# A change to a kernel

A Trainium2 kernel in raw Bass. Each change is traced through the code before it is run; then its result is given, and at the end why.

## The inputs

The reference program's inputs, by name, type and shape:

~~~text
L0_attn_x: float32 [4, 2048, 256]
L0_attn_Wq: float32 [256, 256]
L0_attn_Wk: float32 [256, 256]
L0_attn_Wv: float32 [256, 256]
L0_attn_Wb: float32 [16, 256]
L0_attn_Wo: float32 [256, 256]
L0_attn_conv_q: float32 [256, 4]
L0_attn_conv_k: float32 [256, 4]
L0_attn_conv_v: float32 [256, 4]
L0_attn_o_norm_w: float32 [16]
L0_ffn_gate_w: float32 [32, 256]
L0_ffn_gate_bias: float32 [32]
L0_ffn_expert_gate: float32 [32, 128, 256]
L0_ffn_expert_up: float32 [32, 128, 256]
L0_ffn_expert_down: float32 [32, 256, 128]
L0_ffn_shared_gate: float32 [256, 256]
L0_ffn_shared_up: float32 [256, 256]
L0_ffn_shared_down: float32 [256, 256]
L1_attn_A_log: float32 [16]
L1_attn_B: float32 [16, 256]
L1_attn_C: float32 [256, 16]
L1_attn_D: float32 [256]
L1_attn_W_delta: float32 [256, 256]
L1_attn_b_delta: float32 [256]
L1_ffn_weight: float32 [256, 256]
L1_ffn_bias: float32 [256]
~~~

## The kernel

This version passes the check below. Parts that the changes do not touch are left out, as marked.

~~~python
import concourse.bass as bass
from concourse import mybir
from contextlib import ExitStack
B, D, H, HD = 4, 256, 16, 16
P = 128
G = D // P
TB = 128
CH = 32
NC = TB // CH
N = B * TB
KC = 4
HIST = KC - 1
E, EG, TOPG, TOPK, SCALING = 32, 4, 2, 8, 2.5
EI = 128
SHARED = 2
NS = 16
QB = 32
TILE = 256
EW = 2 * G * EI + D
F32, I32 = mybir.dt.float32, mybir.dt.int32
ALU, ACT, AX = mybir.AluOpType, mybir.ActivationFunctionType, mybir.AxisListType
# ... lines 22 to 30 left out
        self.sem, self.n = sem, 0
    def did(self, instruction):
        instruction.then_inc(self.sem, 1)
        self.n += 1
    def wait(self, engine, back=0):
        engine.wait_ge(self.sem, self.n - back)
def stages(j, NB):
    on = {s: j + ahead for s, ahead in (("A", 2), ("B", 1), ("C", 0), ("P", -1)) if 0 <= j + ahead < NB}
    if "P" in on and (on["P"] + 1) % (NB // 2) == 0:
        on["H"] = on["P"] // (NB // 2)
    return on
def x_places(NB):
    places, used = {}, [0] * X_BANKS
    for j in range(-2, NB + 1):
        on = stages(j, NB)
        for stage, name in X_ORDER:
            if stage in on:
                bank = sum(used) % X_BANKS
# ... lines 49 to 57 stand in the diff
    HB = NB // HALVES
    CAP = B * T // HALVES + TILE
    NTH = B * T // HALVES * TOPK // TILE + E - 1
    NT = HALVES * NTH
    NQ = -(-NTH // P)
    ROWS = E * CAP + E * TILE
    xs = [nc.dram_tensor(f"scr_xs{h}", [ROWS, D], F32, kind="Internal").ap() for h in range(HALVES)]
    ys = nc.dram_tensor("scr_ys", [NT * TILE, D], F32, kind="Internal").ap()
    x1s = nc.dram_tensor("scr_x1", [NB, P, NC * D], F32, kind="Internal").ap()
    places, x_used = x_places(NB)
    with ExitStack() as ctx:
        first = ctx.enter_context(ExitStack())
        def sb(name, shape, dt=F32):
            return ctx.enter_context(nc.sbuf_tensor(name, shape, dt))
        def sb1(name, shape, dt=F32):
            return first.enter_context(nc.sbuf_tensor(name, shape, dt))
        def sem(name):
            return ctx.enter_context(nc.semaphore(name))
        identity = sb("identity", [P, P])
        w_quant = sb("w_quant", [P, G, D])
        one_col = sb("one_col", [P, 1])
        zero_col = sb("zero_col", [P, 1])
# ... lines 80 to 84 left out
        wsel = sb("wsel", [P, NB, NC, TOPK])
        idx = sb("idx", [P, 2, NC, TOPK], I32)
        idx_y = sb("idx_y", [P, NB, NC, TOPK], I32)
        pos8 = sb("pos8", [P, NB, NC, TOPK])
        steps_y = sb("steps_y", [P, HALVES, E])
        oh2 = sb("oh2", [P, NC, TOPK, E])
        sum2 = sb("sum2", [P, NC, TOPK])
        ones_all = sb("ones_all", [P, P])
        macc = sb("macc", [P, NC + 1, E])
        ecap1 = sb("ecap1", [P, E])
        tile_no = sb("tile_no", [P, NQ])
        tab = sb("tab", [P, HALVES, P], I32)
        ztab = sb("ztab", [P, HALVES, E], I32)
        cnt = sb("cnt", [P, E])
        cnt_i = sb("cnt_i", [P, E], I32)
        ntile = sb("ntile", [P, E])
        t_incl = sb("t_incl", [P, E])
        cmp_t = sb("cmp_t", [P, NQ, E])
        mul_t = sb("mul_t", [P, NQ, E])
        tab_f = sb("tab_f", [P, 2, 4])
        zeros = sb("zeros", [P, 2 * D])
        w_delta = sb("w_delta", [P, G, D])
        w_bs = sb("w_bs", [P, G, 2 * NS])
        w_cs = sb("w_cs", [P, D])
        d_diag = sb("d_diag", [P, G, P])
        bias_row = sb("bias_row", [1, D])
        ones_mean = sb("ones_mean", [P, 2 * NS])
        b_delta = sb("b_delta", [P, G])
        qs = sb("qs", [P, NC * D // QB, 3])
# ... lines 114 to 131 stand in the diff
        sq = sb1("sq", [P, 2 * G, N])
        xn = sq[:, 0:G, :].rearrange("p g (c d) -> p (g c) d", d=D)
        xT = sq[:, G:2 * G, :]
        raw = sb1("raw", [P, 3 * G, B, HIST + TB])
        conv = sb1("conv", [P, 3 * G, N])
        beta = sb1("beta", [P, G, N])
        nq = sb1("nq", [P, 2, 2, G, N])
        kne = sb1("kne", [P, 2, G, N])
        kt = sb1("kt", [P, 2, G, NC, B, 2 * HD])
        bv = sb1("bv", [P, 2, G, NC, B, 2 * HD])
        a_c = sb1("a_c", [P, CH, 2 * H])
        tu = sb1("tu", [P, 2, CH, CH])
        tmp = sb1("tmp", [P, 2 * 240])
        tt = sb1("tt", [P, 2, CH, 2 * H])
        pt = sb1("pt", [P, 2, NC, H, CH])
        r_sb = sb1("r_sb", [P, D])
        u_sb = sb1("u_sb", [P, D])
        s_sb = sb1("s_sb", [P, G, B, 2 * HD])
        o = sb1("o", [P, 2, G, NC, B, 2 * HD])
# ... lines 151 to 154 left out
        xT1 = sb1("xT1", [P, G, N])
        silu_s = sb1("silu_s", [P, N])
        h_s = sb1("h_s", [P, SHARED, N])
# ... lines 158 to 173 left out
        oh1 = sq_o[:].rearrange("p (c k e) -> p c k e", c=NC, k=TOPK)
# ... lines 175 to 177 left out
        wr = sb("wr", [P, NW, EW])
        xT2 = sb("xT2", [P, 2, G, TILE])
        sg2 = sb("sg2", [P, 2, TILE])
        h2 = sb("h2", [P, 2, TILE])
        y2 = sb("y2", [P, NY, 2, D])
        NG = 6
        yg = sb("yg", [P, NG, TOPK, D])
# ... lines 185 to 200 left out
        ps = ctx.enter_context(nc.psum_tensor("ps", [P, 8, 512], F32))
# ... lines 202 to 211 left out
        s_init = sem("s_init")
# ... lines 213 to 266 left out
        s_x3 = [sem(f"s_x3{n}") for n in range(3)]
        s_yg = [sem(f"s_yg{n}") for n in range(NG)]
        s_comb = sem("s_comb")
        s_3t = sem("s_3t")
        s_3te = sem("s_3te")
        s_dp = sem("s_dp")
        s_spi = sem("s_spi")
        s_sp = sem("s_sp")
        s_bx = sem("s_bx")
        s_da = sem("s_da")
        s_hs = sem("s_hs")
        s_y = sem("s_y")
        s_yadd = sem("s_yadd")
        s_qt = sem("s_qt")
        s_qte = sem("s_qte")
        s_q = sem("s_q")
        s_fin = sem("s_fin")
        s_store = sem("s_store")
        s_d3, s_dq = sem("s_d3"), sem("s_dq")
# ... lines 286 to 295 stand in the diff
        def filled(engine, name, i):
            bank, use = places[name, i]
            engine.wait_ge(s_xf[bank], use + 1)
            return bank
        def emptied(engine, name, i):
            bank, use = places[name, i]
            engine.wait_ge(s_xe[bank], use + 1)
        def quad(b):
            return slice(32 * b, 32 * b + 32)
        def by_quadrant(dram, sbuf):
            for b in range(B):
                yield dram[b].rearrange("(c t) d -> t c d", t=CH), sbuf[quad(b)]
        @block.sync
        def _(sp):
            for dst, src in constants:
                sp.dma_start(dst, src).then_inc(s_const, 16)
            def load_x(i):
                if i:
                    sp.wait_ge(s_xn["pre"], i)
# ... lines 315 to 328 left out
            for h in range(HALVES):
                for n in range(E):
                    sp.dma_start(xs[h][E * CAP + n * TILE:E * CAP + (n + 1) * TILE, :]
                                 .rearrange("(p r) d -> p (r d)", r=2), zeros[:]).then_inc(s_zero, 16)
            def clear_ends(h):
                sp.wait_ge(s_ztab, h + 1)
                for e in range(E):
                    at = sp.value_load(ztab[0:1, h, e:e + 1], min_val=0, max_val=ROWS - TILE)
                    sp.dma_start(xs[h][bass.ds(at, TILE), :].rearrange("(p r) d -> p (r d)", r=2), zeros[:])\
# ... lines 338 to 347 left out
            sp.wait_ge(s_tab, HALVES)
            sp.wait_ge(s_zero, 16 * 2 * HALVES * E)
            for n in range(2):
                sp.wait_ge(s_scat[n], 16 * NC * TOPK * NB // 2)
            for i in range(NT):
                h, n = i // NTH, i % NTH
                at = sp.value_load(tab[n // P:n // P + 1, h, n % P:n % P + 1], min_val=0, max_val=ROWS - TILE)
                if i >= NX:
                    sp.wait_ge(s_2t, i - NX + 1)
                sp.dma_start(xt[:, i % NX].rearrange("p r d -> p (r d)"),
                             xs[h][bass.ds(at, TILE), :].rearrange("(p r) d -> p (r d)", r=2))\
# ... lines 359 to 363 left out
                sp.dma_start(wr[:, i % NW, :], wexp[bass.ds(e, 1), :, :].rearrange("o p w -> p (o w)"))\
# ... lines 365 to 381 left out
        def _(pool):
            for i in range(NB):
                pool.wait_ge(s_idx, i + 1)
                for c in range(NC):
                    for k in range(TOPK):
# ... lines 387 to 389 left out
            for i in range(NT):
                pool.wait_ge(s_2ye, i + 1)
                pool.dma_start(ys[i * TILE:(i + 1) * TILE, :].rearrange("(p r) d -> p (r d)", r=2),
# ... lines 393 to 396 left out
            for i in range(NB):
                for c in range(NC):
# ... lines 399 to 401 left out
                    for k in range(TOPK):
# ... lines 403 to 406 left out
        def _(pe):
            pe.wait_ge(s_const, ALL_CONST)
            pe.wait_ge(s_ready, 1)
            for g in range(G):
                for n in range(G):
                    last = pe.transpose(ps[:, g, n * P:(n + 1) * P],
                                        qa0[:, n * D + g * P:n * D + (g + 1) * P], identity[:])
                last.then_inc(s_wqp, 1)
            pe.wait_ge(s_wq, 2)
            pe.matmul(ps[:, ST, 0:D], identity[:], zeros[:, 0:D], start=True, stop=True)
# ... lines 417 to 423 left out
            def turn_rows(name, i, src):
                for g in range(G):
                    bank = into(f"{name}{g}", i)
                    for c in range(NC):
                        last = pe.transpose(ps[:, bank, c * P:(c + 1) * P], src[:, c, g * P:(g + 1) * P],
                                            identity[:])
                    done(last, bank)
            def pairs(i, c):
# ... lines 432 to 434 left out
                for b in range(B):
                    for e in range(2):
                        for g in range(G):
                            at = slice(c * P + 32 * b, c * P + 32 * b + 32)
                            for q in range(4):
                                last = pe.matmul(ps[quad(q), AP + g, b * 128 + e * 64:b * 128 + e * 64 + 64],
                                                 kne[quad(q), e, g, at], nq[quad(q), i % 2, :, g, at],
                                                 start=True, stop=True)
                last.then_inc(s_ap, 1)
            def from_state(j, c):
# ... lines 445 to 450 left out
                for kind, bank in ((0, RU), (1, QP)):
                    for g in range(G):
                        for b in range(B):
# ... lines 454 to 460 left out
            def solved(j, c):
# ... lines 462 to 464 left out
                for u in range(H):
                    for q in range(4):
                        last = pe.matmul(ps[quad(q), RU, D + u * HD:D + (u + 1) * HD],
                                         tt[quad(q), c // 2, :, (c % 2) * H + u],
                                         r_sb[quad(q), u * HD:(u + 1) * HD], start=True, stop=True)
                last.then_inc(s_tr, 1)
            def to_state(j, c):
# ... lines 472 to 474 left out
                for g in range(G):
                    for b in range(B):
# ... lines 477 to 483 left out
                for u in range(H):
                    for q in range(4):
                        last = pe.matmul(ps[quad(q), QP, D + u * HD:D + (u + 1) * HD],
                                         pt[quad(q), j % 2, c, u, :],
                                         u_sb[quad(q), u * HD:(u + 1) * HD], start=True, stop=True)
# ... lines 489 to 500 left out
            def norms(i, *ns):
                for n in ns:
                    bank = into(f"NORM{n}", i)
                    pe.wait_ge(s_sq, 4 * i + n + 1)
                    done(pe.matmul(ps[:, bank, :], ones_head[:], sq[:, n, :], start=True, stop=True), bank)
            def attention(p):
                pe.wait_ge(s_oT, p + 1)
                for m in range(2):
                    bank = into(f"WO{m}", p)
                    for c in (2 * m, 2 * m + 1):
                        for k in range(G):
                            last = pe.matmul(ps[:, bank, (c % 2) * D:(c % 2 + 1) * D], oT[:, k, c * P:(c + 1) * P],
                                             w_o[:, k, :], start=k == 0, stop=k == G - 1)
                    done(last, bank)
            def logits(p):
                pe.wait_ge(s_xn["route"], p + 1)
                turn_rows("RT", p, xn_r[:, p % 2])
                bank = into("LG", p)
                emptied(pe, "RT0", p)
                emptied(pe, "RT1", p)
                for c in range(NC):
                    for k in range(G):
# ... lines 523 to 532 stand in the diff
                emptied(pe, "SU0", p)
                emptied(pe, "SU1", p)
                for m in range(2):
                    bank = into(f"SD{m}", p)
# ... lines 537 to 543 stand in the diff
                bank = into("RK", p)
                pe.matmul(ps[:, bank, 0:NC * E], before[:], took[:].rearrange("p c e -> p (c e)"),
                          start=True, stop=False)
                done(pe.matmul(ps[:, bank, 0:NC * E], ones_all[:], macc[:, 0:NC, :].rearrange("p c e -> p (c e)"),
                               start=False, stop=True), bank)
            def tables(h):
                bank = into("CN", h)
                done(pe.matmul(ps[:, bank, 0:E], ones_all[:], macc[:, NC, :], start=True, stop=True), bank)
                pe.wait_ge(s_tabf, h + 1)
                bank = into("TB", h)
                done(pe.transpose(ps[0:8, bank, 0:P], tab_f[:].rearrange("p w q -> p (w q)"), identity[:]), bank)
            for j in range(-2, NB + 1):
                on = stages(j, NB)
                a, b_, p = on.get("A"), on.get("B"), on.get("P")
                A, Bs, C, Ps = a is not None, b_ is not None, "C" in on, p is not None
                if C:
                    from_state(j, 0)
                if Bs:
# ... lines 562 to 577 left out
                if Ps:
                    attention(p)
                if C:
                    from_state(j, 1)
                if Bs:
                    pairs(b_, 3)
                if A:
                    project(a, 3, 4)
                if C:
                    solved(j, 1)
                if A:
                    project(a, 5)
                if C:
                    to_state(j, 1)
                if A:
                    project(a, 6, 7)
                if Ps:
                    logits(p)
# ... lines 596 to 608 stand in the diff
                    shared_down(p)
                if A:
                    norms(a, 0, 1)
                if C:
                    from_state(j, 3)
                if A:
                    norms(a, 2, 3)
                if C:
                    solved(j, 3)
                if Ps:
                    ranks(p)
                if C:
                    to_state(j, 3)
                if "H" in on:
                    tables(on["H"])
            for bank in range(2):
                pe.wait_ge(s_xe[bank], x_used[bank])
            def turn_tile(i):
# ... lines 627 to 629 left out
                for k in range(G):
                    for r in range(2):
                        last = pe.transpose(ps[:, i % 2, k * TILE + r * P:k * TILE + (r + 1) * P],
                                            xt[:, i % NX, r, k * P:(k + 1) * P], identity[:])
                last.then_inc(s_2t, 1)
            def up_tile(i):
# ... lines 636 to 639 left out
                for half in range(2):
                    for k in range(G):
                        at = half * G * EI + k * EI
                        last = pe.matmul(ps[:, 2 + i % 2, half * TILE:(half + 1) * TILE], wr[:, i % NW, at:at + EI],
                                         xT2[:, i % 2, k, :], start=k == 0, stop=k == G - 1)
                last.then_inc(s_2g, 1)
            def down_tile(i):
# ... lines 647 to 649 left out
                for r in range(2):
                    last = pe.matmul(ps[:, 4 + i % 2, r * D:(r + 1) * D], h2[:, i % 2, r * P:(r + 1) * P],
                                     wr[:, i % NW, 2 * G * EI:], start=True, stop=True)
                last.then_inc(s_2y, 1)
            pe.wait_ge(s_tab, HALVES)
# ... lines 655 to 663 left out
            def deltas(i):
# ... lines 665 to 667 left out
                for g in range(G):
                    if i:
                        pe.wait_ge(s_3te, 2 * (i - 1) + g + 1)
                    for c in range(NC):
                        last = pe.transpose(ps[:, g, c * P:(c + 1) * P], xa[:, c, g * P:(g + 1) * P], identity[:])
# ... lines 673 to 676 left out
                for g in range(G):
                    for k in range(G):
                        last = pe.matmul(ps[:, 2 + g, :], w_delta[:, k, g * P:(g + 1) * P], xT3[:, k, :],
# ... lines 680 to 683 left out
                for b in range(B):
                    for k in range(G):
                        pe.matmul(ps[quad(b), 4, TB:2 * TB], w_bs[:, k, :],
                                  xT3[:, k, :].rearrange("p (c b t) -> p b c t", c=NC, b=B)[:, b],
                                  start=k == 0, stop=k == G - 1)
            def mean_delta(i):
                pe.wait_ge(s_sp, 4 * (i + 1))
                for b in range(B):
                    for n in range(4):
                        last = pe.matmul(ps[quad(b), 4, 0:TB], ones_mean[:],
                                         sq3[:, n, :].rearrange("p (c b t) -> p b c t", c=NC, b=B)[:, b],
                                         start=n == 0, stop=n == 3)
                last.then_inc(s_bx, 1)
            def skips(i):
# ... lines 698 to 700 left out
                for m in range(2):
                    for c in (2 * m, 2 * m + 1):
                        for k in range(G):
                            at = (c % 2) * D + k * P
                            pe.matmul(ps[:, 5 + m, at:at + P], xT3[:, k, c * P:(c + 1) * P], d_diag[:, k, :],
                                      start=c % 2 == 0 and k == 0, stop=False, skip_group_check=True)
            def outputs(i):
                pe.wait_ge(s_hs, i + 1)
                for m in range(2):
                    for c in (2 * m, 2 * m + 1):
                        for b in range(B):
                            last = pe.matmul(ps[quad(b), 5 + m, (c % 2) * D:(c % 2 + 1) * D],
                                             hs[quad(b), c * CH:(c + 1) * CH], w_cs[quad(b), :],
                                             start=False, stop=True, skip_group_check=True)
                last.then_inc(s_y, 1)
            def quant(i):
                pe.wait_ge(s_xn["quant"], i + 1)
                for g in range(G):
                    bank = (7, 5)[g]
                    for c in range(NC):
                        last = pe.transpose(ps[:, bank, c * P:(c + 1) * P], xq[:, c, g * P:(g + 1) * P], identity[:])
                    last.then_inc(s_qt, 1)
                pe.wait_ge(s_qte, 2 * (i + 1))
                for m in range(2):
                    for c in (2 * m, 2 * m + 1):
# ... lines 726 to 728 left out
                        last = pe.matmul(ps[:, 6 + m, (c % 2) * D:(c % 2 + 1) * D], ones_all[0:1, :], bias_row[0:1, :],
# ... lines 730 to 741 left out
        def _(act):
# ... lines 743 to 745 left out
            def empty(name, i, dst, func=ACT.Copy, **more):
                bank = filled(act, name, i)
                src = ps[:, bank, :]
                if len(dst.shape) == 3:
                    src = src.rearrange("p (c d) -> p c d", c=dst.shape[1])
# ... lines 751 to 756 left out
            def key_halves(i):
# ... lines 758 to 760 left out
                for e in range(2):
                    nc.scalar.activation(kne[:, e], conv[:, G:2 * G, :], ACT.Copy, scale=par[:, e:e + 1])\
# ... lines 763 to 772 left out
            def raws(i, *ns):
                for n in ns:
# ... lines 775 to 779 left out
                    nc.scalar.activation(raw[:, n, :, HIST:].rearrange("p b (c t) -> p c b t", c=NC),
                                         ps[:, bank, :].rearrange("p (c b t) -> p c b t", c=NC, b=B), ACT.Copy)\
# ... lines 782 to 812 left out
            def inverses(p):
                act.wait_ge(s_ored, p + 1)
                nc.scalar.activation(o_rs[:], o_rs[:], ACT.Ln, bias=eps_col[:], scale=1.0 / HD).then_inc(s_oln, 1)
                act.wait_ge(s_oln, p + 1)
                nc.scalar.activation(o_rs[:], o_rs[:], ACT.Exp, scale=-0.5).then_inc(s_orn, 1)
            def halves(name, i, dst):
                for g in range(G):
                    empty(f"{name}{g}", i, dst[:, g, :])
# ... lines 821 to 824 left out
            def gate(p, n):
                if n:
                    emptied(act, f"SU{n - 1}", p)
                empty(f"SG{n}", p, silu_s[:], ACT.Silu)
            act.wait_ge(s_ready, 1)
            for j in range(-2, NB + 1):
                on = stages(j, NB)
                a, b_, p = on.get("A"), on.get("B"), on.get("P")
# ... lines 833 to 839 left out
                if A:
                    halves("XT", a, xT)
# ... lines 842 to 857 left out
                if Ps:
                    halves("RT", p, xT1)
# ... lines 860 to 872 left out
            for i in range(NT):
# ... lines 874 to 876 left out
                nc.scalar.activation(sg2[:, i % 2, :], ps[:, 2 + i % 2, 0:TILE], ACT.Silu).then_inc(s_2s, 1)
# ... lines 878 to 882 left out
            def delta(i):
# ... lines 884 to 888 left out
                for g in range(G):
# ... lines 890 to 892 left out
                    nc.scalar.activation(sq3[:, g, :], ps[:, 2 + g, :], ACT.Abs, bias=b_delta[:, g:g + 1])\
                        .then_inc(s_spi, 1)
                    nc.scalar.activation(sq3[:, 2 + g, :], ps[:, 2 + g, :], ACT.Relu, bias=b_delta[:, g:g + 1])\
# ... lines 896 to 920 left out
        def _(dve):
            V = nc.vector
            sA, sB, sP, sT, s3, sQ, sI = (Steps(s) for s in (s_dA, s_dB, s_dP, s_dT, s_d3, s_dq, s_init))
            def norm_stats(src, ph, st):
# ... lines 925 to 930 left out
                V.tensor_scalar(std[ph][:], mv[ph][:, :, 1], 1e-5, None, ALU.add).then_inc(s_var[ph], 1)
            def normalize(dst, src, ph, i, st):
# ... lines 933 to 935 left out
                for c in range(NC):
                    last = V.tensor_scalar(dst[:, c, :], src[:, c, :], mv[ph][:, c, 0:1],
                                           std[ph][:, c:c + 1], ALU.subtract, ALU.mult)
# ... lines 939 to 941 left out
            def quantize(qa, qb, qc, n, st):
# ... lines 943 to 948 left out
                st.did(V.tensor_reduce(qs[:, 0:n, 0], blk(qb), AX.X, ALU.max))
                st.wait(dve)
                st.did(V.tensor_scalar(qs[:, 0:n, 1], qs[:, 0:n, 0], 1.0 / 7.5, 1e-30, ALU.mult, ALU.max))
# ... lines 952 to 954 left out
                st.did(V.tensor_tensor(blk(qb), blk(qa), per_block(2), ALU.mult))
# ... lines 956 to 958 left out
                st.did(V.tensor_scalar(qc, qc, 1.0, STEP_MAGIC, ALU.max, ALU.mult))
                st.wait(dve)
                st.did(V.tensor_tensor(qa, qb, qc, ALU.add))
                st.wait(dve)
                st.did(V.tensor_tensor(qa, qa, qc, ALU.subtract))
                st.wait(dve)
                st.did(V.tensor_tensor(qb, qa, qb, ALU.subtract))
                st.wait(dve)
                st.did(V.scalar_tensor_tensor(qb, qb, 16 * STEP_MAGIC, qc, ALU.mult, ALU.is_equal))
                st.wait(dve)
                st.did(V.tensor_tensor(qb, qb, qc, ALU.mult))
                st.wait(dve)
                st.did(V.scalar_tensor_tensor(qa, qb, -1.0 / (8 * STEP_MAGIC), qa, ALU.mult, ALU.add))
                st.wait(dve)
                return V.tensor_tensor(blk(qa), blk(qa), per_block(1), ALU.mult)
            V.memset(zeros[:], 0.0).then_inc(s_init, 1)
            sI.n = 1
            sI.did(V.memset(raw[:, :, :, TB:TB + HIST], 0.0))
            sI.did(V.memset(eps_col[:], 1e-6))
            sI.did(V.memset(one_col[:], 1.0))
            sI.did(V.memset(zero_col[:], 0.0))
            sI.did(V.memset(ones_all[:], 1.0))
            sI.did(V.memset(least_col[:], 1e-12))
            sI.did(V.memset(less_col[:], -1e-12))
            sI.did(V.memset(macc[:], 0.0))
            sI.did(V.memset(tab_f[:], 0.0))
# ... lines 985 to 993 stand in the diff
                dve.wait_ge(s_x, 64 * (i + 1))
                norm_stats(x_in, "pre", sA)
            def pre_rows(i):
                normalize(xn, x_in, "pre", i, sA).then_inc(s_xn["pre"], 1)
            def tap(i, n, k):
                if k == 0:
                    emptied(dve, f"PROJ{n}", i)
                else:
                    tapped[n]()
                dst = conv[:, n, :].rearrange("p (c b t) -> p c b t", c=NC, b=B)
                src = raw[:, n, :, k:k + TB].rearrange("p b (c t) -> p c b t", c=NC)
                for c in range(NC):
                    last = V.scalar_tensor_tensor(dst[:, c], src[:, c], conv_w[:, n // G, n % G, k:k + 1], dst[:, c],
                                                  ALU.mult, ALU.add)
                    if c < NC - 1:
                        sA.did(last)
                if k < HIST - 1:
                    sA.did(last)
                    at = sA.n
                    tapped[n] = lambda: dve.wait_ge(s_dA, at)
# ... lines 1014 to 1020 left out
            def products(i):
# ... lines 1022 to 1024 left out
                sA.did(V.scalar_tensor_tensor(nq[:, i % 2, 1], conv[:, 0:G, :], HD ** -0.5, sq[:, 0:G, :],
                                              ALU.mult, ALU.mult))
                V.tensor_tensor(conv[:, G:2 * G, :], conv[:, G:2 * G, :], sq[:, G:2 * G, :], ALU.mult)\
# ... lines 1028 to 1031 left out
                sA.did(V.scalar_tensor_tensor(nq[:, i % 2, 0], conv[:, G:2 * G, :], -1.0, beta[:], ALU.mult, ALU.mult))
                dve.wait_ge(s_silu, 6 * (i + 1))
                V.tensor_tensor(conv[:, 2 * G:3 * G, :], conv[:, 2 * G:3 * G, :], beta[:], ALU.mult)\
# ... lines 1035 to 1042 left out
            def pair_tiles(i, c):
# ... lines 1044 to 1048 left out
                got = ps[:, AP:AP + G, :].rearrange("p g (u k t) -> p (g u) k t", k=2, t=CH)
                sB.did(V.tensor_tensor(a_c[:, :, (c % 2) * H:(c % 2 + 1) * H].rearrange("p t u -> p u t"),
                                       got[:, :, 0, :], m_strict[:].unsqueeze(1).broadcast_to([P, H, CH]), ALU.mult))
                V.tensor_tensor(pt[:, i % 2, c], got[:, :, 1, :], m_incl[:].unsqueeze(1).broadcast_to([P, H, CH]),
                                ALU.mult).then_inc(s_apf, 1)
# ... lines 1054 to 1057 left out
            def solve_diagonal():
                sB.wait(dve)
                flat = tu[:].rearrange("p s i k -> p (s i k)").rearrange("p (s r) -> p s r", s=2)
                sT.did(V.memset(flat[:, :, 0:CH * CH:CH + 1], 1.0))
            def solve(j0, j1):
                for j in range(j0, j1):
                    rows = CH - 1 - j
                    part = tmp[:, 0:2 * rows * j].rearrange("p (s i k) -> p s i k", s=2, k=j)
                    sT.wait(dve)
                    sT.did(V.tensor_tensor(part, tu[:, :, j + 1:, j:j + 1].broadcast_to([P, 2, rows, j]),
                                           tu[:, :, j:j + 1, 0:j].broadcast_to([P, 2, rows, j]), ALU.mult))
                    sT.wait(dve)
                    sT.did(V.tensor_tensor(tu[:, :, j + 1:, 0:j], tu[:, :, j + 1:, 0:j], part, ALU.add))
# ... lines 1071 to 1077 left out
            def right_side(j, c):
# ... lines 1079 to 1081 left out
                V.tensor_tensor(r_sb[:].rearrange("p (g n) -> p g n", g=G),
                                ps[:, RU, 0:D].rearrange("p (g n) -> p g n", g=G),
                                bv[:, j % 2, :, c].rearrange("p g b m -> p g (b m)"), ALU.add).then_inc(s_rev, 1)
            def new_state(j, c):
# ... lines 1086 to 1088 left out
                V.tensor_tensor(s_sb[:].rearrange("p g b m -> p (g b) m"),
                                ps[:, ST, 0:D].rearrange("p (n m) -> p n m", m=2 * HD),
                                s_mask[:].unsqueeze(1).broadcast_to([P, G * B, 2 * HD]), ALU.mult).then_inc(s_sev, 1)
                dve.wait_ge(s_pu, n + 1)
                V.tensor_reduce(o[:, j % 2, :, c].rearrange("p g b m -> p g (b m)"),
                                ps[:, QP, :].rearrange("p (k g x) -> p g x k", k=2, g=G), AX.X, ALU.add)\
                    .then_inc(s_oev, 1)
            def head_sums(p):
                dve.wait_ge(s_osq, p + 1)
                V.tensor_reduce(o_rs[:], sq_o[:].rearrange("p (n d) -> p n d", d=HD), AX.X, ALU.add)\
                    .then_inc(s_ored, 1)
            def head_norm(p):
                dve.wait_ge(s_orn, p + 1)
                flat = o[:, p % 2].rearrange("p g c b m -> p (g c b m)")
                rows = flat.rearrange("p (n d) -> p n d", d=HD)
                V.tensor_tensor(rows, rows, o_rs[:].unsqueeze(2).broadcast_to([P, NC * H, HD]), ALU.mult)\
# ... lines 1105 to 1109 left out
            def residual(p):
                row = x_res[:].rearrange("p (m two) d -> p m (two d)", two=2)
                dve.wait_ge(s_xres, 64 * (p + 1))
                for m in range(2):
                    bank = filled(dve, f"WO{m}", p)
                    V.tensor_tensor(row[:, m], row[:, m], ps[:, bank, :], ALU.add).then_inc(s_xe[bank], 1)
# ... lines 1116 to 1118 left out
            def route_rows(p):
                if p >= 2:
                    dve.wait_ge(s_scat[p % 2], 16 * NC * TOPK * (p // 2))
                normalize(xn_r[:, p % 2], x_res, "route", p, sP).then_inc(s_xn["route"], 1)
            def choose(p):
                st = sP
                emptied(dve, "LG", p)
                st.did(V.tensor_tensor(choice[:], scores[:], gbias_row[:].unsqueeze(1).broadcast_to([P, NC, E]),
                                       ALU.add))
# ... lines 1128 to 1133 left out
                st.did(V.tensor_tensor(gsum[:], top_g[:, :, :, 0], top_g[:, :, :, 1], ALU.add))
# ... lines 1135 to 1140 left out
                st.did(V.tensor_tensor(cmp2[:], cmp2[:], lower_tri[:].unsqueeze(1).broadcast_to([P, NC, EG, EG]),
                                       ALU.mult))
                st.wait(dve)
                st.did(V.tensor_tensor(cmp1[:], cmp1[:], cmp2[:], ALU.add))
                st.wait(dve)
                st.did(V.tensor_reduce(gmask[:], cmp1[:], AX.X, ALU.add))
                st.wait(dve)
                st.did(V.tensor_scalar(gmask[:], gmask[:], float(TOPG), None, ALU.is_lt))
                st.wait(dve)
                grouped = choice[:].rearrange("p c (g s) -> p (c g) s", s=S)
                st.did(V.tensor_tensor(grouped, grouped, gmask[:].rearrange("p c g -> p (c g)").unsqueeze(2)
                                       .broadcast_to([P, NC * EG, S]), ALU.mult))
                st.wait(dve)
                st.did(V.tensor_scalar(choice[:], choice[:], 0.0, None, ALU.add))
# ... lines 1155 to 1165 left out
                for c in range(NC):
                    last = V.tensor_tensor(macc[:, c + 1, :], macc[:, c, :], took[:, c, :], ALU.add)
# ... lines 1168 to 1171 left out
                st.did(V.tensor_tensor(gw[:], took[:], scores[:], ALU.mult))
                st.wait(dve)
                st.did(V.tensor_reduce(wsum[:], gw[:], AX.X, ALU.add))
                st.wait(dve)
                st.did(V.tensor_scalar(wsum[:], wsum[:], 1e-20, None, ALU.add))
# ... lines 1177 to 1179 left out
                st.did(V.scalar_tensor_tensor(gw[:], gw[:], SCALING, wsum[:].unsqueeze(2).broadcast_to([P, NC, E]),
                                              ALU.mult, ALU.mult))
            def slots(p):
                st = sP
                bank = filled(dve, "RK", p)
                V.tensor_tensor(posv[:], ps[:, bank, 0:NC * E].rearrange("p (c e) -> p c e", c=NC),
                                ecap1[:].unsqueeze(1).broadcast_to([P, NC, E]), ALU.add).then_inc(s_xe[bank], 1)
                emptied(dve, "RK", p)
                st.did(V.tensor_tensor(posv[:], posv[:], took[:], ALU.mult))
# ... lines 1189 to 1192 left out
                st.did(V.tensor_scalar(idx[:, p % 2], pos8[:, p], -1.0, None, ALU.add))
                st.did(V.tensor_tensor(oh1, posv[:].unsqueeze(2).broadcast_to([P, NC, TOPK, E]),
                                       pos8[:, p].unsqueeze(3).broadcast_to([P, NC, TOPK, E]), ALU.is_equal))
                st.wait(dve)
                st.did(V.tensor_tensor(oh1, oh1, gw[:].unsqueeze(2).broadcast_to([P, NC, TOPK, E]), ALU.mult))
                st.wait(dve)
                V.tensor_reduce(wsel[:, p], oh1, AX.X, ALU.add).then_inc(s_idx, 1)
            def gated(p, n):
                emptied(dve, f"SG{n}", p)
                bank = filled(dve, f"SU{n}", p)
                V.tensor_tensor(h_s[:, n, :], silu_s[:], ps[:, bank, :], ALU.mult).then_inc(s_xe[bank], 1)
            def shared_rows(p):
                row = x_res[:].rearrange("p (m two) d -> p m (two d)", two=2)
                for m in range(2):
                    bank = filled(dve, f"SD{m}", p)
                    V.tensor_tensor(row[:, m], row[:, m], ps[:, bank, :], ALU.add).then_inc(s_xe[bank], 1)
# ... lines 1209 to 1211 left out
            def tables(h):
# ... lines 1213 to 1217 left out
                V.scalar_tensor_tensor(ztab[:, h], cnt[:], -1.0, ecap1[:], ALU.add, ALU.add).then_inc(s_ztab, 1)
                st.did(V.tensor_scalar(cnt_i[:], cnt[:], float(TILE - 1), None, ALU.add))
# ... lines 1220 to 1225 left out
                st.did(V.tensor_scalar(steps_y[:, h, 1:], ntile[:, 0:E - 1], float(TILE), -float(CAP),
                                       ALU.mult, ALU.add))
                st.did(V.tensor_tensor_scan(t_incl[:], ones_all[:, 0:E], ntile[:], zero_col[:], ALU.mult, ALU.add))
                st.wait(dve)
                upto = t_incl[:].unsqueeze(1).broadcast_to([P, NQ, E])
                st.did(V.tensor_tensor(cmp_t[:], upto, tile_no[:].unsqueeze(2).broadcast_to([P, NQ, E]), ALU.is_le))
                st.wait(dve)
                st.did(V.tensor_reduce(tab_f[:, 1, 0:NQ], cmp_t[:], AX.X, ALU.add))
                st.did(V.tensor_tensor(mul_t[:], cmp_t[:], upto, ALU.mult))
                st.wait(dve)
                st.did(V.tensor_reduce(tab_f[:, 0, 0:NQ], mul_t[:], AX.X, ALU.max))
                st.wait(dve)
                st.did(V.tensor_tensor(tab_f[:, 0, 0:NQ], tile_no[:], tab_f[:, 0, 0:NQ], ALU.subtract))
                st.wait(dve)
                st.did(V.tensor_scalar(tab_f[:, 0, 0:NQ], tab_f[:, 0, 0:NQ], float(TILE), None, ALU.mult))
                st.wait(dve)
                st.did(V.scalar_tensor_tensor(tab_f[:, 0, 0:NQ], tab_f[:, 1, 0:NQ], float(CAP), tab_f[:, 0, 0:NQ],
                                              ALU.mult, ALU.add))
                st.wait(dve)
                V.tensor_scalar(tab_f[:, 1, 0:NQ], tab_f[:, 1, 0:NQ], float(E - 1), None, ALU.min).then_inc(s_tabf, 1)
# ... lines 1246 to 1249 left out
            for j in range(-2, NB + 1):
                on = stages(j, NB)
                a, b_, p = on.get("A"), on.get("B"), on.get("P")
# ... lines 1253 to 1328 left out
            def rows_of_y(p):
                h = p // HB
                st = s3
                shape = [P, NC, TOPK, E]
                st.did(V.tensor_tensor(oh2[:], pos8[:, p].unsqueeze(3).broadcast_to(shape),
                                       ecap1[:].unsqueeze(1).unsqueeze(1).broadcast_to(shape), ALU.is_ge))
                st.wait(dve)
                st.did(V.tensor_tensor(oh2[:], oh2[:], steps_y[:, h].unsqueeze(1).unsqueeze(1).broadcast_to(shape),
                                       ALU.mult))
                st.wait(dve)
                st.did(V.tensor_reduce(sum2[:], oh2[:], AX.X, ALU.add))
                st.wait(dve)
                V.scalar_tensor_tensor(idx_y[:, p], sum2[:], float(h * NTH * TILE - 1), pos8[:, p], ALU.add, ALU.add)\
# ... lines 1342 to 1344 left out
            for i in range(NT):
# ... lines 1346 to 1350 left out
                V.tensor_tensor(h2[:, i % 2, :], sg2[:, i % 2, :], ps[:, 2 + i % 2, TILE:2 * TILE], ALU.mult)\
# ... lines 1352 to 1354 left out
            def combine(i, c):
                n = NC * i + c
                dve.wait_ge(s_yg[n % NG], 16 * TOPK * (n // NG + 1))
# ... lines 1358 to 1360 left out
                for k in range(TOPK):
                    if k:
                        s3.wait(dve)
                    last = V.scalar_tensor_tensor(row, yg[:, n % NG, k, :], wsel[:, i, c, k:k + 1], row,
                                                  ALU.mult, ALU.add)
                    if k < TOPK - 1:
# ... lines 1367 to 1375 left out
            def scan(i):
                dve.wait_ge(s_da, 2 * (i + 1))
                sQ.did(V.tensor_tensor(d_bx[:], d_all[:], ps[:, 4, TB:2 * TB], ALU.mult))
# ... lines 1379 to 1381 left out
                V.tensor_tensor_scan(hs[:], d_a[:], d_bx[:], h_last[:], ALU.mult, ALU.add).then_inc(s_hs, 1)
                dve.wait_ge(s_hs, i + 1)
                sQ.did(V.tensor_copy(h_last[:], hs[:, TB - 1:TB]))
            def add(i):
                row = x3[:, i % 3].rearrange("p (m two) d -> p m (two d)", two=2)
                dve.wait_ge(s_y, i + 1)
                for m in range(2):
                    sQ.did(V.tensor_tensor(row[:, m], row[:, m], ps[:, 5 + m, :], ALU.add))
# ... lines 1390 to 1398 left out
            def finish(i):
                row = x3[:, i % 3].rearrange("p (m two) d -> p m (two d)", two=2)
                dve.wait_ge(s_q, i + 1)
                for m in range(2):
                    last = V.tensor_tensor(row[:, m], row[:, m], ps[:, 6 + m, :], ALU.add)
# ... lines 1404 to 1406 left out
            for c in range(NC):
                combine(0, c)
            tail_means(0)
            tail_rows(0)
            for i in range(NB):
                scan(i)
                more = i + 1 < NB
                if more:
                    combine(i + 1, 0)
                    combine(i + 1, 1)
                add(i)
                if more:
                    combine(i + 1, 2)
                    combine(i + 1, 3)
                quant(i)
                if more:
                    tail_means(i + 1)
                    tail_rows(i + 1)
# ... lines 1425 to 1430 stand in the diff
    def halves(w):
        return np.ascontiguousarray(w.T.reshape(G, P, -1).transpose(1, 0, 2))
    def expert(gate, up, down):
# ... lines 1434 to 1450 stand in the diff
        "x": a["L0_attn_x"],
        "wproj": np.ascontiguousarray(np.stack([halves(w) for w in proj], 2)),
        "wo": halves(a["L0_attn_Wo"]),
# ... lines 1454 to 1472 stand in the diff
        "onorm": np.tile(a["L0_attn_o_norm_w"], P // HD)[:, None],
# ... lines 1474 to 1486 stand in the diff
           for n, v in arrays.items()}
    out = nc.dram_tensor("out", a["L0_attn_x"].shape, F32, kind="ExternalOutput").ap()
    network_kernel(nc, **aps, out=out)
    r = run_bass_kernel_spmd(nc, [{f"in_{n}": v for n, v in arrays.items()}], core_ids=[0])
    return r.results[0]["out"]
~~~

## The check

Each version is built for the chip and then run in the instruction-level simulator with its race detector on. The run must end, and the outputs must be finite and agree with the reference within bounds. A version can fail by a data race, a semaphore race, a deadlock, NaN or inf, wrong values, a read of memory that it has not written, or a refusal by the build. The simulator fills memory that was never written with NaN and refuses most reads of bytes that still belong to an earlier tile.

## Change 1, to the kernel above

~~~diff
--- before.py
+++ after.py
@@ -49,9 +49,8 @@
                 places[name, on[stage]] = bank, used[bank]
                 used[bank] += 1
     return places, used
-def network_kernel(nc, x, wproj, wo, wdelta, wb_state, wgate, wc_state, wsg, wsu, wsd, wexp, wquant,
-                   ident, heads, mean, ddiag, brow, gbrow, convw, onorm, alog, bdelta, lower,
-                   strict, incl, smask, parity, ltri, ecap, tiles, out):
+def network_kernel(nc, x, wproj, wo, wdelta, wb_state, wgate, wc_state, wshared, wexp, wquant, sel,
+                   ident, heads, mean, drow, brow, gbrow, convw, onorm, alog, bdelta, lower, out):
     T = x.shape[1]
     NB = T // TB
     HALVES = 2
@@ -114,18 +113,19 @@
         w_proj = sb1("w_proj", [P, G, 4, D])
         w_o = sb1("w_o", [P, G, D])
         w_gate = sb1("w_gate", [P, G, E])
-        w_sg = sb1("w_sg", [P, G, SHARED * EI])
-        w_su = sb1("w_su", [P, G, SHARED * EI])
-        w_sd = sb1("w_sd", [P, SHARED, D])
+        w_shared = sb1("w_shared", [P, SHARED, EW])
         ones_head = sb1("ones_head", [P, P])
         gbias_row = sb1("gbias_row", [P, E])
         conv_w = sb1("conv_w", [P, 3, G, KC])
         o_norm = sb1("o_norm", [P, 1])
         lower_tri = sb1("lower_tri", [P, EG, EG])
+        eye = sb1("eye", [P, CH])
+        caps = sb1("caps", [P, E])
         m_strict = sb1("m_strict", [P, CH])
         m_incl = sb1("m_incl", [P, CH])
         s_mask = sb1("s_mask", [P, 2 * HD])
         par = sb1("par", [P, 2])
+        upto = sb1("upto", [P, P])
         before = sb1("before", [P, P])
         x_in = sb1("x_in", [P, NC, D])
         x_res = sb1("x_res", [P, NC, D])
@@ -286,10 +286,11 @@
         constants = ((qa0.rearrange("p (o d) -> p o d", d=D), wquant), (identity[:], ident), (a_log[:], alog),
                      (o_norm[:], onorm), (w_proj[:], wproj), (conv_w[:], convw), (ones_head[:], heads),
                      (w_o[:], wo), (w_gate[:], wgate), (gbias_row[:], gbrow), (lower_tri[:], lower),
-                     (w_sg[:], wsg), (w_su[:], wsu), (w_sd[:], wsd), (m_strict[:], strict), (m_incl[:], incl),
-                     (s_mask[:], smask), (par[:], parity), (before[:], ltri), (ecap1[:], ecap),
-                     (tile_no[:], tiles), (w_delta[:], wdelta), (w_bs[:], wb_state), (w_cs[:], wc_state),
-                     (d_diag[:], ddiag), (bias_row[:], brow), (ones_mean[:], mean), (b_delta[:], bdelta))
+                     (w_shared[:], wshared), (w_delta[:], wdelta), (w_bs[:], wb_state),
+                     (d_diag[:].rearrange("p k d -> p (k d)"), drow), (bias_row[:], brow[0:1, :]),
+                     (ones_mean[:], mean), (b_delta[:], bdelta))
+        constants += tuple((w_cs[32 * b:32 * b + 32, :], wc_state[32 * b:32 * b + 32, b * D:(b + 1) * D])
+                           for b in range(B))
         ALL_CONST = 16 * len(constants)
         CHUNKS = NC * NB
         block = ctx.enter_context(nc.Block())
@@ -523,10 +524,11 @@
                         last = pe.matmul(ps[:, bank, c * E:(c + 1) * E], xT1[:, k, c * P:(c + 1) * P],
                                          w_gate[:, k, :], start=k == 0, stop=k == G - 1)
                 done(last, bank)
-            def shared_up(p, name, weights, n):
+            def shared_up(p, name, part, n):
                 bank = into(f"{name}{n}", p)
                 for k in range(G):
-                    last = pe.matmul(ps[:, bank, :], weights[:, k, n * EI:(n + 1) * EI], xT1[:, k, :],
+                    at = part * G * EI + k * EI
+                    last = pe.matmul(ps[:, bank, :], w_shared[:, n, at:at + EI], xT1[:, k, :],
                                      start=k == 0, stop=k == G - 1)
                 done(last, bank)
             def shared_down(p):
@@ -537,7 +539,7 @@
                     for c in (2 * m, 2 * m + 1):
                         for n in range(SHARED):
                             last = pe.matmul(ps[:, bank, (c % 2) * D:(c % 2 + 1) * D], h_s[:, n, c * P:(c + 1) * P],
-                                             w_sd[:, n, :], start=n == 0, stop=n == SHARED - 1)
+                                             w_shared[:, n, 2 * G * EI:], start=n == 0, stop=n == SHARED - 1)
                     done(last, bank)
             def ranks(p):
                 pe.wait_ge(s_took, p + 1)
@@ -596,13 +598,13 @@
                 if C:
                     from_state(j, 2)
                 if Ps:
-                    shared_up(p, "SG", w_sg, 0)
-                    shared_up(p, "SU", w_su, 0)
+                    shared_up(p, "SG", 0, 0)
+                    shared_up(p, "SU", 1, 0)
                 if C:
                     solved(j, 2)
                 if Ps:
-                    shared_up(p, "SG", w_sg, 1)
-                    shared_up(p, "SU", w_su, 1)
+                    shared_up(p, "SG", 0, 1)
+                    shared_up(p, "SU", 1, 1)
                 if C:
                     to_state(j, 2)
                 if Ps:
@@ -985,9 +987,28 @@
             V.memset(s_sb[:], 0.0).then_inc(s_sev, 1)
             dve.wait_ge(s_const, ALL_CONST)
             dve.wait_ge(s_aneg, 1)
+            sI.wait(dve)
             sI.did(V.tensor_scalar(a_neg[:], a_neg[:], -1.0, None, ALU.mult))
             for g in range(G):
                 sI.did(V.tensor_scalar(w_o[:, g, :], w_o[:, g, :], o_norm[:], None, ALU.mult))
+                sI.did(V.tensor_tensor(d_diag[:, g, :], d_diag[:, g, :], identity[:], ALU.mult))
+            sI.did(V.tensor_reduce(eye[:], identity[:].rearrange("p (q t) -> p t q", t=CH), AX.X, ALU.add))
+            sI.did(V.tensor_reduce(s_mask[:], ones_head[:].rearrange("p (q t) -> p t q", t=2 * HD), AX.X, ALU.add))
+            sI.did(V.tensor_tensor_scan(upto[:], ones_all[:], identity[:], zero_col[:], ALU.mult, ALU.add))
+            sI.did(V.memset(caps[:], float(CAP)))
+            sI.wait(dve)
+            sI.did(V.tensor_tensor_scan(m_incl[:], ones_all[:, 0:CH], eye[:], zero_col[:], ALU.mult, ALU.add))
+            sI.did(V.tensor_copy(par[:], s_mask[:].rearrange("p (e m) -> p e m", e=2)[:, :, 0]))
+            sI.did(V.tensor_tensor(before[:], upto[:], identity[:], ALU.subtract))
+            sI.did(V.tensor_reduce(tile_no[:, 0:1], upto[:], AX.X, ALU.add))
+            sI.did(V.tensor_tensor_scan(ecap1[:], ones_all[:, 0:E], caps[:], zero_col[:], ALU.mult, ALU.add))
+            sI.wait(dve)
+            sI.did(V.tensor_tensor(m_strict[:], m_incl[:], eye[:], ALU.subtract))
+            sI.did(V.tensor_scalar(tile_no[:, 0:1], tile_no[:, 0:1], -1.0, float(P), ALU.mult, ALU.add))
+            sI.did(V.tensor_scalar(ecap1[:], ecap1[:], 1.0 - CAP, None, ALU.add))
+            sI.wait(dve)
+            for n in range(1, NQ):
+                sI.did(V.tensor_scalar(tile_no[:, n:n + 1], tile_no[:, 0:1], float(n * P), None, ALU.add))
             sI.wait(dve)
             quantize(qa0, qb0, qc0, G * D // QB, sI).then_inc(s_ready, 1)
             def pre_means(i):
@@ -1425,6 +1446,7 @@
                 finish(i)
 def kernel(**inputs):
     import numpy as np
+    import ml_dtypes
     import concourse.bacc as bacc
     from concourse.bass_utils import run_bass_kernel_spmd
     a = {k: np.asarray(v) for k, v in inputs.items()}
@@ -1434,17 +1456,11 @@
         return np.concatenate([halves(gate).reshape(P, -1), halves(up).reshape(P, -1), down.T], 1)
     proj = [a["L0_attn_Wq"], a["L0_attn_Wk"], a["L0_attn_Wv"], np.repeat(a["L0_attn_Wb"], HD, 0)]
     L1B = np.concatenate([a["L1_attn_B"]] * 2, 0)
-    ct = np.zeros((B, 32, D), np.float32)
-    ct[:, 0:NS] = a["L1_attn_C"].T
+    ct = np.zeros((B, 32, B, D), np.float32)
+    for b in range(B):
+        ct[b, 0:NS, b] = a["L1_attn_C"].T
+    sg, su, sd = a["L0_ffn_shared_gate"], a["L0_ffn_shared_up"], a["L0_ffn_shared_down"]
     eye = np.eye(P, dtype=np.float32)
-    T = a["L0_attn_x"].shape[1]
-    HALVES = 2
-    CAP = B * T // HALVES + TILE
-    NQ = -(-(B * T // HALVES * TOPK // TILE + E - 1) // P)
-    ddiag = np.zeros((P, G, P), np.float32)
-    ddiag[np.arange(P), :, np.arange(P)] = a["L1_attn_D"].reshape(G, P).T
-    at = np.arange(P)
-    step = np.arange(CH)
     def rows(v):
         return np.ascontiguousarray(np.broadcast_to(v, (P,) + v.shape))
     arrays = {
@@ -1454,19 +1470,21 @@
         "wdelta": halves(a["L1_attn_W_delta"]),
         "wb_state": halves(L1B),
         "wgate": halves(a["L0_ffn_gate_w"]),
-        "wc_state": ct.reshape(P, D),
-        "wsg": halves(a["L0_ffn_shared_gate"]),
-        "wsu": halves(a["L0_ffn_shared_up"]),
-        "wsd": np.ascontiguousarray(a["L0_ffn_shared_down"].T.reshape(SHARED, EI, D).transpose(1, 0, 2)),
+        "wc_state": ct.reshape(P, B * D),
+        "wshared": np.ascontiguousarray(np.stack(
+            [expert(sg[n * EI:(n + 1) * EI], su[n * EI:(n + 1) * EI], sd[:, n * EI:(n + 1) * EI])
+             for n in range(SHARED)], 1)),
         "wexp": np.ascontiguousarray(np.stack(
             [expert(a["L0_ffn_expert_gate"][e], a["L0_ffn_expert_up"][e], a["L0_ffn_expert_down"][e])
              for e in range(E)])),
         "wquant": np.ascontiguousarray(a["L1_ffn_weight"].reshape(G, P, D).transpose(1, 0, 2)),
+        "sel": np.ascontiguousarray(np.tile(np.repeat(np.eye(E), P, 1).reshape(E, E, P), (3, 1, 1))
+                                    .astype(ml_dtypes.bfloat16)),
         "ident": eye,
         "heads": np.kron(np.eye(P // HD), np.ones((HD, HD))).astype(np.float32),
         "mean": np.full((P, 2 * NS), 1.0 / D, np.float32),
-        "ddiag": ddiag,
-        "brow": a["L1_ffn_bias"][None],
+        "drow": rows(a["L1_attn_D"]),
+        "brow": rows(a["L1_ffn_bias"]),
         "gbrow": rows(a["L0_ffn_gate_bias"]),
         "convw": np.ascontiguousarray(np.stack(
             [a[f"L0_attn_conv_{n}"].reshape(G, P, KC) for n in "qkv"], 0).transpose(2, 0, 1, 3)),
@@ -1474,13 +1492,6 @@
         "alog": np.tile(a["L1_attn_A_log"], P // NS)[:, None],
         "bdelta": np.ascontiguousarray(a["L1_attn_b_delta"].reshape(G, P).T),
         "lower": rows(np.tril(np.ones((EG, EG), np.float32), -1)),
-        "strict": (step[None, :] > at[:, None] % CH).astype(np.float32),
-        "incl": (step[None, :] >= at[:, None] % CH).astype(np.float32),
-        "smask": (np.arange(2 * HD)[None, :] // HD == at[:, None] // HD % 2).astype(np.float32),
-        "parity": (np.arange(2)[None, :] == at[:, None] // HD % 2).astype(np.float32),
-        "ltri": (at[:, None] < at[None, :]).astype(np.float32),
-        "ecap": rows((np.arange(E) * CAP + 1).astype(np.float32)),
-        "tiles": (np.arange(NQ)[None, :] * P + at[:, None]).astype(np.float32),
     }
     nc = bacc.Bacc("TRN2", target_bir_lowering=False, num_devices=1)
     aps = {n: nc.dram_tensor(f"in_{n}", v.shape, mybir.dt.from_np(v.dtype), kind="ExternalInput").ap()
~~~

### Trace

1. The diff, hunk by hunk.
- Signature: `wsg, wsu, wsd, ddiag, strict, incl, smask, parity, ltri, ecap, tiles` go; `wshared, sel, drow` come.
- Buffers: `w_shared [P, 2, 768]` replaces three weight tiles; `eye`, `caps`, `upto` are new in `first`.
- `constants`: fewer loads, `d_diag` from `drow`, `w_cs` in four quadrant DMAs.
- `shared_up` and `shared_down`: new indices into `w_shared`; the four callers pass `part`.
- Vector setup: builds `d_diag`, `s_mask`, `m_incl`, `m_strict`, `par`, `before`, `tile_no`, `ecap1` on `s_init`.
- Host: arrays to match, with an added bf16 `sel`.

2. Names. The parameters are x, wproj, wo, wdelta, wb_state, wgate, wc_state, wshared, wexp, wquant, sel, ident, heads, mean, drow, brow, gbrow, convw, onorm, alog, bdelta, lower, out. Each but `out`, which is made separately, has a key in `arrays`, and every dropped key has left both sides. No printed line reads `sel`; it is an input that stays unused. `upto` inside `tables(h)` is a local of that function, so it does not touch the new tensor. The host's `T`, `at` and `step` served only the removed arrays.

3. Space. The shared weights took 2048 + 2048 + 2048 bytes per partition; `w_shared` takes 2·768·4 = 6144, the same. Growth is `eye` 128, `caps` 128 and `upto` 512, 768 bytes in all in the first phase. The total cannot be formed from the printed lines and the growth is small.

4. Shared weights. `expert(gate, up, down)` gives 256 gate columns (k·128 + e), 256 up columns, then 256 columns of `down.T`. With part 0, k = 0, 1 the slices are 0:128 and 128:256; with part 1 they are 256:384 and 384:512. The down slice starts at 2·2·128 = 512 and is 256 wide. For n = 1 the host takes rows 128:256 of gate and up and columns 128:256 of down, as the old slices did. Partition is the D-half row for gate and up, and the expert hidden unit for down, matching `xT1` and `h_s`. Start and stop flags are unchanged.

5. Constants. `ALL_CONST = 16 * len(constants)` comes after `constants +=`, so it counts the four added DMAs, and `sp` iterates the same final tuple. Both printed waits, PE's and Vector's, use the full total. The Trainium skill says that intermediate semaphore values do not tell which bytes landed (DMA: Bandwidth & Descriptors); the full total does.

6. `w_cs`. Host `ct[b, 0:NS, b] = C.T`, viewed `[P, 4·256]`. DMA b reads rows 32b to 32b+31 and columns 256b to 256b+255, which is `ct[b, :, b]`: 16 rows of C.T and 16 zero rows. For b = 0 and b = 3 this equals the old `ct`. All 128 partitions are written.

7. `d_diag`. The load puts D[k·128 + d] at [p, k, d] on every partition. Multiplying by `identity` leaves D[k·128 + p] at d = p, the old `ddiag`. It reads DMA-loaded bytes after `dve.wait_ge(s_const, ALL_CONST)`. `bias_row` takes row 0 of the repeated bias, equal to the old `[None]`.

8. Is the first scan reading `ones_all` and `zero_col` before their memsets finish? The page on VectorE warns that consecutive Vector instructions do not make a same-engine read after write safe, so a wait is needed. The added `sI.wait(dve)` before `a_neg` waits for the whole count: `sI.n = 1` accounts for the `zeros` increment, and nine `did` calls make 10. It covers both memsets. Closed by that line.

9. First group values. `eye[p, t]` sums identity over q at column 32q + t: 1 where t = p mod 32. `s_mask[p, t]` sums `ones_head` over the four blocks: 1 where t // 16 = (p // 16) mod 2, the old `smask`. `upto` scans identity: state = 1·state + id, giving 1 for t ≥ p. `caps` is CAP. None of these reads another's result within the group.

10. Second group, after `sI.wait`. `m_incl` scans `eye`: 1 for t ≥ p mod 32, as `incl`. `par` takes columns 0 and 16 of `s_mask`: e = (p // 16) mod 2, as `parity`. `before` = `upto` − identity: 1 for p < t, as `ltri`. `tile_no[:, 0:1]` = sum of `upto` = 128 − p. `ecap1[e]` = (e + 1)·CAP. Each operand was written before the wait.

11. Third group, after another wait. `m_strict` = `m_incl` − `eye`: t > p mod 32. `tile_no` column 0 becomes −(128 − p) + 128 = p; for p = 0 that is 0, for 127 it is 127. `ecap1` becomes (e + 1)·CAP + 1 − CAP = e·CAP + 1; e = 0 gives 1, e = 31 gives 31·CAP + 1, as `ecap`. Fp32 holds these integers exactly below 2^24. Then a wait, and columns n ≥ 1 read column 0 and add n·128, the old `tiles`. These are disjoint columns, and `NQ` columns are covered.

12. Legality. All new Vector operands are fp32 in SBUF starting at partition 0, so two-input instructions start in one quadrant. The reductions use `AX.X` on the last axis of a strided view; the output counts are 32, 32 and 1 per partition. The scans take the form already used for `t_incl`. No partition crosses in any of them.

13. Could another engine read these before Vector has written them? PE reads `before`, `d_diag` and `w_cs` after `pe.wait_ge(s_ready, 1)`. ACT reads `par` in `key_halves`, reached in the loop after `act.wait_ge(s_ready, 1)`. `s_ready` is incremented by the last instruction of `quantize`, which follows an `sI.wait(dve)` over every new `did`, including the last `tile_no` columns. Vector's own readers, such as `pair_tiles` with `m_strict` and `tables` with `ecap1`, come behind that wait too. The DMA-written tiles now overwritten by Vector are `d_diag` and `w_o` only, both behind `s_const`.

14. Is a count on `s_init` shifted? The order of the memsets is untouched, so values 1 to 10 mean the same; the added increments come later. Waits on `s_init` by other engines are in left-out lines, and the printed lines show no other engine waiting on a later value.

15. Weighing. No hunk yields a wrong value, an unordered access or an unwritten read. The riskiest new access is PE's read of Vector-built `before` and `d_diag`, formerly DMA-loaded; `pe.wait_ge(s_ready, 1)` with the `sI.wait(dve)` ahead of `quantize` closes it. The unused `sel` and the unseen space total leave a small doubt. The forecast is that it passes.

Verdict before the run: it passes the check (chance of passing: 92 in 100).

### Result

The version passed the check. It also gave the right result on a Trainium2 chip.

## Why change 1 passed

A near version failed with a data race:

~~~text
RaceCondition: Single-core race (core 0)
READ(ones_all) without proper synchronization with prior op WRITE(ones_all) which is DVE instruction #6, but this READ is only synchronized with DVE instructions through #0.
Prior Instruction I-46699 : DVE Memset out=[dt.float32@ones_all_set:[[128, 128], [1, 128]]] mode=Const constant=1065353216  update:S[s_init]++1
[cut]
~~~

From that version to this one:

~~~diff
--- before.py
+++ after.py
@@ -988,4 +988,5 @@
             dve.wait_ge(s_const, ALL_CONST)
             dve.wait_ge(s_aneg, 1)
+            sI.wait(dve)
             sI.did(V.tensor_scalar(a_neg[:], a_neg[:], -1.0, None, ALU.mult))
             for g in range(G):
~~~

The place most likely to break is the Vector setup. Some constants that used to arrive by DMA behind `s_const` are now computed from `ones_all` and `zero_col`, which Vector itself fills by memset. The first such reader is `V.tensor_tensor_scan(upto[:], ones_all[:], identity[:], zero_col[:], ALU.mult, ALU.add)`.

Neither `dve.wait_ge(s_const, ALL_CONST)` nor `dve.wait_ge(s_aneg, 1)` covers those memsets. The added `sI.wait(dve)` does: the count there is 10, one for `zeros` and nine `did` calls.

The near version differs by that one line. Its message names a read of `ones_all` synchronized only "through #0" against "DVE instruction #6", a Memset with constant 1065353216 (1.0) that updates `s_init`. That is `sI.did(V.memset(ones_all[:], 1.0))`, the sixth Vector memset printed. The message does not print the reader; it is likely the `upto` scan, the first printed Vector read of `ones_all`.

The deciding rule is in the message and in the Trainium skill's VectorE page: program order on Vector does not make a same-engine read after write safe. The later `sI.wait(dve)` lines separate each derived group from the next, and `s_ready` covers PE and ACT.

The trace in hindsight. The forecast was right. Step 8 decided it: it asked whether the scan outruns the memsets, counted 10 on `s_init`, and closed the doubt with the very line that the near version lacks. Steps 9 to 11 recount correctly: 128 − p becomes p, (e + 1)·CAP + 1 − CAP becomes e·CAP + 1. Step 7 holds too, since `identity` is loaded under `s_const`.

Two steps contain a false detail that does not change the forecast. Step 13 says that Vector overwrites only `d_diag` and `w_o` among the DMA-written tiles, but `quantize` also overwrites `qa0`, which `constants` loads; that write too stands behind `s_const`. Step 12 gives every new reduction a strided view, but the one into `tile_no[:, 0:1]` reads plain `upto[:]`.

Step 3 rested on a space total that the printed lines cannot give, and step 14 on left-out waits for `s_init`. Step 2 could see only the printed lines for readers of `sel`. The passing run settles the space doubt, the unused `sel` and the count shift.

To carry over. When constants once loaded by DMA are instead computed on Vector from tiles that Vector memset earlier, check that a semaphore wait covering those memsets, or an explicit drain, stands before the first computed read; a wait on the semaphore of DMAs issued without waiting for those memsets does not cover them.
